# A change to a kernel

A Trainium2 kernel in raw Bass. Each change is traced through the code before it is run; then its result is given, and at the end why.

## The inputs

From the reference program:

~~~python
kernel_name = 'mk_gnn_ffn_d1_gnn_r32_ab21f8'
~~~

The reference program's inputs, by name, type and shape:

~~~text
x: float32 [3125, 256]
src: int32 [50000]
dst: int32 [50000]
L0_gnn_eps: float32 [1]
L0_gnn_W1: float32 [256, 512]
L0_gnn_b1: float32 [512]
L0_gnn_W2: float32 [512, 256]
L0_gnn_b2: float32 [256]
L0_gnn_gamma: float32 [256]
L0_gnn_beta: float32 [256]
L0_ffn_router_w: float32 [32, 256]
L0_ffn_router_b: float32 [32]
L0_ffn_W1: float32 [32, 256, 64]
L0_ffn_b1: float32 [32, 64]
L0_ffn_W2: float32 [32, 64, 256]
L0_ffn_b2: float32 [32, 256]
~~~

## The kernel

This version passes the check below. Parts that the changes do not touch are left out, as marked.

~~~python
from contextlib import ExitStack
import concourse.bass as bass
from concourse import mybir
ALU = mybir.AluOpType
ACT = mybir.ActivationFunctionType
AX = mybir.AxisListType
F32 = mybir.dt.float32
F16 = mybir.dt.float16
I32 = mybir.dt.int32
P = 128
LN_EPS = 1e-5
BN_EPS = 1e-5
WSCALE = 256.0
HSCALE = 16.0
W_BOUND = 120.0
H_BOUND = 2000.0
XSCALE = 2048.0
EPART = 125
W = 5
QUAD = 4
BPS = 2 * QUAD
STEPS = 10
GN = STEPS * BPS * W
SLOTS = 8
SPARE_ROWS = SLOTS * P
def ceil_div(a, b):
    return -(-a // b)
def chained(eng, sem):
    count = [0]
    def link(ins):
        count[0] += 1
        ins.then_inc(sem, 1)
        eng.wait_ge(sem, count[0])
    return link
def rsqrt(link, vec, r, root, var, t):
    link(vec.reciprocal(r, root))
    link(vec.scalar_tensor_tensor(out=t, in0=r, scalar=-0.5, in1=var, op0=ALU.mult, op1=ALU.mult))
    link(vec.tensor_tensor(t, t, r, ALU.mult))
    link(vec.scalar_tensor_tensor(out=r, in0=t, scalar=1.5, in1=r, op0=ALU.add, op1=ALU.mult))
def gnn_moe_kernel(nc, x, src, dst, eps, gw1, gb1, gw2, gb2, gamma, beta, rw, rb, ew1, eb1, ew2, eb2, out):
    N, D = x.shape
    E = src.shape[0]
    H = gw1.shape[1]
    NE, _, EH = ew1.shape
    T = ceil_div(N, P)
    LAST = N - (T - 1) * P
    KD = D // P
    KH = H // P
    EK = E // EPART
    GROUPS = ceil_div(N, GN)
    NP = GROUPS * GN
    BLOCKS = NP // W
    BC = ceil_div(BLOCKS, P)
    Z = T * W
    ZP = Z + 1
    CHUNKS = (N + NE * (P - 1)) // P
    TPP = T // (STEPS // 2)
    XG = 5
    XT = T // XG
    assert NP == T * P and D == 2 * P and EPART * EK == E and T % XG == 0 and QUAD * ZP <= 512
    DW = D + 1
    by_expert = nc.dram_tensor("by_expert", [CHUNKS * P, DW], F32, kind="Internal").ap()
    top = ExitStack()
    def sb(name, shape, dt, ctx=top):
        return ctx.enter_context(nc.sbuf_tensor(name, shape, dt))
    def psum(name, shape, dt, ctx):
        return ctx.enter_context(nc.psum_tensor(name, shape, dt))
    def sem(name, ctx):
        return ctx.enter_context(nc.semaphore(name))
    with top:
        ident = sb("ident", [P, P], F32)
        ones16 = sb("ones16", [P, P], F16)
        xt = sb("xt", [P, T, D], F32)
        xs = sb("xs", [P, T, DW], F32)
# ... lines 75 to 106 left out
        found = sb("found", [P, BC], F32, agg)
        dve, act_, pe_, pool_ = nc.vector, nc.scalar, nc.tensor, nc.gpsimd
        def gather_row(pool, c, gathered):
            for i, edges in enumerate((dst, src)):
                pool_.indirect_dma_start(
                    rows[:, c, i, :], None, edges.rearrange("(e a) -> e a", a=1),
                    bass.IndirectOffsetOnAxis(ap=idx[:, c:c + 1], axis=0)
                ).then_inc(gathered, 16)
        def turn_row(c, turned_ps):
            for i in range(2):
                last = pe_.transpose(turned_ps[:, i, c * P:(c + 1) * P], rowsf[:, c, i, :], ident[:])
            return last
        def unpack_rows(link, c0, c1, counted=None):
            n = (c1 - c0) * P
            s = slice(c0 * P, c1 * P)
            link(dve.tensor_scalar(ti[:, s], srcT[:, s], P - 1, None, ALU.bitwise_and))
            link(dve.tensor_copy(slo2[:, s], ti[:, s].unsqueeze(2).broadcast_to([P, n, 2])))
            link(dve.tensor_scalar(ti[:, s], srcT[:, s], P.bit_length() - 1, None, ALU.arith_shift_right))
            link(dve.tensor_tensor(f1[:, s], dstT[:, s], thr[:, s], ALU.subtract))
# ... lines 126 to 133 left out
            link(dve.scalar_tensor_tensor(out=f1[:, s], in0=f1[:, s], scalar=1.0, in1=f2[:, s],
                                          op0=ALU.add, op1=ALU.mult))
            link(dve.tensor_scalar(z2[:, s], f1[:, s].unsqueeze(2).broadcast_to([P, n, 2]), -1.0, None, ALU.add))
        BATCH = 4
        batches = [(t, min(BATCH, T - t)) for t in range(0, T, BATCH)]
        def turn_self(pe, i, selfT, self_turned, self_kept, xs_ready=None):
            t0, n = batches[i]
            if xs_ready is not None:
                pe.wait_ge(xs_ready, t0 + n)
            if i >= 1:
                pe.wait_ge(self_kept, KD * i)
            for k in range(KD):
                for j in range(n):
                    last = pe_.transpose(selfT[:, k, j * P:(j + 1) * P], xs[:, t0 + j, k * P:(k + 1) * P], ident[:])
            last.then_inc(self_turned, 1)
        def keep_self(act, i, selfT, self_turned, self_kept):
            t0, n = batches[i]
            act.wait_ge(self_turned, i + 1)
            for k in range(KD):
                act_.activation(hT[:, k, t0 * P:(t0 + n) * P], selfT[:, k, 0:n * P], ACT.Copy,
                                scale=selfw[:]).then_inc(self_kept, 1)
        class Pass:
            def __init__(self, tag, ctx):
                self.zoh = sb(f"zoh{tag}", [P, 2, BPS, ZP], F16, ctx)
                self.soh = sb(f"soh{tag}", [P, 2, BPS, P], F16, ctx)
                self.at = sb(f"at{tag}", [P, 2, T, GN], F16, ctx)
                self.build_ps = psum(f"build_ps{tag}", [P, 2, 2, 512], F32, ctx)
                self.h_ps = psum(f"h_ps{tag}", [P, 2, KD, 512], F32, ctx)
                names = ("onehots_ready", "built", "at_ready", "ax_done", "h_added")
                self.sems = [nc.alloc_semaphore(f"{n}{tag}") for n in names]
                self.s_oh, self.s_built, self.s_at, self.s_ax, self.s_h = self.sems
            def onehots(self, vec, step, u, wait):
                if wait:
                    vec.wait_ge(self.s_built, step - 1)
                for to, n, vals in ((self.zoh, ZP, z2), (self.soh, P, slo2)):
                    dve.tensor_tensor(
                        to[:, u].rearrange("p b (i two) -> p b i two", two=2),
                        iota16[:, 0:n].rearrange("p (i two) -> p i two", two=2).unsqueeze(1)
                        .broadcast_to([P, BPS, n // 2, 2]),
                        vals[:, bass.ds(step * BPS, BPS), :].unsqueeze(2).broadcast_to([P, BPS, n // 2, 2]),
                        ALU.is_equal).then_inc(self.s_oh, 1)
            def add(self, vec, g):
                vec.wait_ge(self.s_ax, g + 1)
                for k in range(KD):
                    cols = hT[:, k, g * GN:(g + 1) * GN]
                    dve.scalar_tensor_tensor(out=cols, in0=self.h_ps[:, g % 2, k, 0:GN], scalar=1.0 / XSCALE,
                                             in1=cols, op0=ALU.mult, op1=ALU.add).then_inc(self.s_h, 1)
            def vector_group(self, vec, g, self_kept=None):
                self.onehots(vec, g * STEPS, 0, g > 0)
                self.onehots(vec, g * STEPS + 1, 1, g > 0)
                if g == 2 and self_kept is not None:
                    vec.wait_ge(self_kept, KD * len(batches))
                if g >= 2:
                    self.add(vec, g - 2)
                with vec.Fori(1, STEPS // 2) as i:
                    self.onehots(vec, i * 2 + g * STEPS, 0, True)
                    self.onehots(vec, i * 2 + g * STEPS + 1, 1, True)
            def build(self, pe, step, u, wait):
                pe.wait_ge(self.s_oh, 2 * step + 2)
                if wait:
                    pe.wait_ge(self.s_at, 2 * step - 2)
                for b in range(BPS):
                    last = pe_.matmul(self.build_ps[:, u, b // QUAD, (b % QUAD) * ZP:(b % QUAD + 1) * ZP],
                                      self.soh[:, u, b, :], self.zoh[:, u, b, :], start=True, stop=True)
                last.then_inc(self.s_built, 1)
            def sums(self, g, t, start, stop):
                for k in range(KD):
                    for part in range(2):
                        last = pe_.matmul(
                            self.h_ps[:, g % 2, k, 0:GN],
                            xhl[:, bass.ds(t, 1), part, k * P:(k + 1) * P].rearrange("p a b -> p (a b)"),
                            self.at[:, g % 2, bass.ds(t, 1), :].rearrange("p a b -> p (a b)"),
                            start=start and part == 0, stop=stop and part == 1, skip_group_check=True)
                return last
            def pair(self, pe, g, i, first, final, split_ready=None, between=None):
# ... lines 209 to 225 left out
            def tensor_group(self, pe, g, split_ready=None):
                self.pair(pe, g, 0, True, False, split_ready)
                with pe.Fori(1, STEPS // 2 - 1) as i:
                    self.pair(pe, g, i, False, False, split_ready)
                self.pair(pe, g, STEPS // 2 - 1, False, True, split_ready)
            def keep(self, act, g, i, u):
                act.wait_ge(self.s_built, g * STEPS + 2 * i + u + 1)
                for q in range(2):
                    to = self.at[:, g % 2, :, bass.ds((2 * i + u) * BPS * W + q * QUAD * W, QUAD * W)]
                    fr = self.build_ps[:, u, q, 0:QUAD * ZP].rearrange("p (b z) -> p b z", z=ZP)[:, :, 0:Z]
                    act_.activation(to.rearrange("p t (b r) -> p b t r", r=W),
                                    fr.rearrange("p b (t r) -> p b t r", r=W), ACT.Copy).then_inc(self.s_at, 1)
            def scalar_group(self, act, g):
                if g >= 2:
                    act.wait_ge(self.s_ax, g - 1)
                with act.Fori(0, STEPS // 2) as i:
                    self.keep(act, g, i, 0)
                    self.keep(act, g, i, 1)
        with ExitStack() as ctx:
# ... lines 245 to 298 left out
            EARLY = 2
            def self_of(step):
                i = step - (STEPS - len(batches))
                return i if i >= 0 else None
            @block.sync
            def _(sp):
# ... lines 305 to 313 left out
                sp.dma_start(xt[0:LAST, T - 1, :], x[(T - 1) * P:N, :]).then_inc(s_x[XG - 1], 16)
                sp.dma_start(epsT[:], eps.rearrange("(a b) -> a b", a=1).broadcast_to([P, 1])).then_inc(s_eps, 16)
                for sbuf, dram in (
                    (w1[:], gw1.rearrange("(k p) h -> p k h", p=P)),
# ... lines 318 to 329 left out
            def _(pool):
                link = chained(pool, s_pool)
                pool_.iota(thr[:], [[W, BC * P]], base=0, channel_multiplier=0,
                           allow_small_or_imprecise_dtypes=True).then_inc(s_const, 1)
                pool_.memset(ones16[:], 1.0).then_inc(s_const, 1)
                pool_.memset(xt[:, T - 1, :], 0.0).then_inc(s_tail, 1)
                pool_.iota(thrc[:], [[W * P, BC]], base=0, channel_multiplier=W,
# ... lines 337 to 358 left out
            def _(pe):
                pe.wait_ge(s_hb, 1)
                pe.wait_ge(s_const, 3)
                for c in range(BC):
                    last = pe_.matmul(counts_ps[:, c:c + 1], heads_below[:, c * P:(c + 1) * P],
                                      ones16[0:EPART, 0:1], start=True, stop=True)
                last.then_inc(s_hc, 1)
                pe.wait_ge(s_late, 3)
# ... lines 367 to 371 left out
                def between(step):
                    if self_of(step) is not None:
                        turn_self(pe, self_of(step), selfT, s_selfT, s_self, s_xs)
# ... lines 375 to 380 left out
                pe.wait_ge(one.s_at, 2 * STEPS * GROUPS)
                pe_.matmul(one.build_ps[0:1, 0, 0, 0:1], foundp[:], ones32[:], start=True, stop=True)\
                   .then_inc(s_sum, 1)
                one.tensor_group(pe, GROUPS)
            @block.scalar
            def _(act):
                def keep_row(c):
                    act.wait_ge(s_rows[c], 32)
                    act_.activation(rowsf[:, c], rows[:, c], ACT.Copy).then_inc(s_rowsf, 1)
                    act.wait_ge(s_turned, c + 1)
                    s = slice(c * P, (c + 1) * P)
                    act_.activation(dstT[:, s], turned_ps[:, 0, s], ACT.Copy).then_inc(s_turnedk, 1)
                    act_.activation(srcT[:, s], turned_ps[:, 1, s], ACT.Copy).then_inc(s_turnedk, 1)
                def split(g):
                    act.wait_ge(s_xs, (g + 1) * XT)
                    act_.activation(xhl[:, g * XT:(g + 1) * XT, 0, :], xs[:, g * XT:(g + 1) * XT, 0:D],
                                    ACT.Copy).then_inc(s_hi, 1)
# ... lines 398 to 416 left out
            def _(vec):
                link = chained(vec, s_dve)
                def split_weights(j):
# ... lines 420 to 426 left out
                    elif what == 1:
                        vec.wait_ge(s_split, i + 1)
                        dve.scalar_tensor_tensor(out=lo, in0=w, scalar=WSCALE, in1=hi, op0=ALU.mult,
                                                 op1=ALU.subtract)
                    else:
                        for h in range(2):
                            dve.bn_stats(wst[:, 2 * i + h, :], w[:, h * (n // 2):(h + 1) * (n // 2)])
                def group_stats(g):
                    vec.wait_ge(s_x[g], 16 if g < XG - 1 else 32)
                    for t in range(g * XT, (g + 1) * XT):
                        dve.bn_stats(stats[:, t, :], xt[:, t, :]).then_inc(s_stats, 1)
# ... lines 438 to 466 left out
                def layernorm(a, b):
                    for t in range(a, b):
                        dve.tensor_scalar(xs[:, t, 0:D], xt[:, t, :], mv[:, t, 0:1], rstd[:, t:t + 1],
                                          ALU.subtract, ALU.mult).then_inc(s_xs, 1)
# ... lines 471 to 503 left out
        with nc.If(everything != E):
# ... lines 505 to 511 left out
                def _(pe):
                    for i in range(len(batches)):
                        turn_self(pe, i, selfT, s_selfT, s_self)
                @block.scalar
                def _(act):
                    for i in range(len(batches)):
                        keep_self(act, i, selfT, s_selfT, s_self)
                @block.vector
                def _(vec):
                    dve.memset(wanted[:], 0.0)
                    dve.memset(idx[:], 0)
                    dve.memset(counted[:], 1.0)
                @block.gpsimd
                def _(pool):
                    pool_.iota(edge_id[:], [[0, 1]], base=0, channel_multiplier=1,
                               allow_small_or_imprecise_dtypes=True)
            s_rows = nc.alloc_semaphore("rows_gathered_g")
            with nc.Fori(0, ceil_div(E, P)) as i:
                with ExitStack() as ctx:
                    turned_ps = psum("turned_ps_g", [P, 2, 1024], F32, ctx)
                    s_rowsf = nc.alloc_semaphore("rows_as_float_g")
                    s_turned = nc.alloc_semaphore("rows_turned_g")
                    s_dve = nc.alloc_semaphore("vector_chain_g")
                    with nc.Block() as block:
                        @block.gpsimd
                        def _(pool):
                            for c in range(BC):
                                gather_row(pool, c, s_rows)
                            pool.wait_ge(s_rows, (i + 1) * 32 * BC)
                        @block.tensor
                        def _(pe):
                            pe.wait_ge(s_rowsf, 1)
                            for c in range(BC):
                                last = turn_row(c, turned_ps)
                            last.then_inc(s_turned, 1)
                        @block.vector
                        def _(vec):
# ... lines 549 to 555 left out
                            link(dve.tensor_scalar(wanted[:], wanted[:], float(P), None, ALU.add))
                            link(dve.tensor_scalar(idx[:], wanted[:].broadcast_to([P, BC]), float(E - P), None,
                                                   ALU.min))
                            link(dve.tensor_scalar(skipped[:], wanted[:], float(E - P), 0.0, ALU.subtract, ALU.max))
# ... lines 560 to 566 left out
                        def _(vec):
                            for g in range(GROUPS):
                                again.vector_group(vec, g)
                            again.add(vec, GROUPS - 2)
                            again.add(vec, GROUPS - 1)
                        @block.tensor
                        def _(pe):
                            for g in range(GROUPS + 1):
                                again.tensor_group(pe, g)
                        @block.scalar
                        def _(act):
                            for g in range(GROUPS):
                                again.scalar_group(act, g)
# ... lines 580 to 584 left out
        EWC = KD * EH + D + 2
        ew = sb("ew", [P, NE, EWC], F32)
        C1, C2 = KD * EH, KD * EH + D
        with ExitStack() as ctx:
# ... lines 589 to 619 left out
            def _(pool):
                pool_.iota(nobody[:].rearrange("p (r i) -> p r i", i=SLOTS), [[0, CHUNKS // SLOTS], [P, SLOTS]], base=N,
                           channel_multiplier=1).then_inc(s_zeros, 1)
                pool_.memset(zeros[:], 0.0).then_inc(s_zeros, 1)
                pool.wait_ge(s_zeros, 2)
                pool_.memset(ew[EH:P, :, C1:EWC], 0.0).then_inc(s_ew0, 1)
                pool.wait_ge(s_ew0, 1)
                pool_.memset(ew[0:EH, :, C2:EWC], 0.0).then_inc(s_ew0, 1)
            @block.sync
            def _(sp):
# ... lines 630 to 636 left out
                pages_of = by_expert.rearrange("(c p) d -> p c d", p=P)
                sp.dma_start(pages_of[:, :, 0:D], zeros[:].unsqueeze(1).broadcast_to([P, CHUNKS, D]))\
                  .then_inc(s_zeroed, 16)
                sp.dma_start(pages_of[:, :, D], nobody[:].bitcast(F32), allow_slow_non_contiguous=True).then_inc(s_zeroed, 16)
                sp.dma_start(out[N:N + SPARE_ROWS, :].rearrange("(c p) d -> p c d", p=P),
                             zeros[:].unsqueeze(1).broadcast_to([P, SLOTS, D])).then_inc(s_zeroed, 16)
                sp.wait_ge(s_ew, 64)
                sp.wait_ge(s_zeroed, 48)
            PRODUCTS = ((0, 0), (0, 1), (1, 0))
            @block.tensor
            def _(pe):
                def up(g, u, wait):
                    pe.wait_ge(s_hlo, g + 1)
                    for m in range(KH):
                        if wait:
                            pe.wait_ge(s_relu, (g - 1) * KH + m + 1)
                        for k in range(KD):
                            for i, (a, b) in enumerate(PRODUCTS):
                                last = pe_.matmul(up_ps[:, m, 0:GN], w1s[:, a, k, m * P:(m + 1) * P],
                                                  hs[:, u, b, k, :], start=(k == 0 and i == 0),
                                                  stop=(k == KD - 1 and i == 2))
                        last.then_inc(s_up, 1)
                def down(g, u, wait):
                    if wait:
                        pe.wait_ge(s_kept, (g - 1) * KD)
                    for f in range(KD):
                        for m in range(KH):
                            if f == 0:
                                pe.wait_ge(s_hidlo, g * KH + m + 1)
                            for i, (a, b) in enumerate(PRODUCTS):
                                last = pe_.matmul(down_ps[:, u, f, 0:GN], w2s[:, a, m, f * P:(f + 1) * P],
                                                  hids[:, u, b, m, :], start=(m == 0 and i == 0),
                                                  stop=(m == KH - 1 and i == 2))
                        last.then_inc(s_down, 1)
# ... lines 671 to 682 left out
                pe.wait_ge(s_broken, 1)
                pe_.matmul(up_ps[0:1, 0, 0:1], brokenp[:], ones32[:], start=True, stop=True).then_inc(s_over, 1)
                down(GROUPS - 1, 1, True)
            @block.scalar
            def _(act):
                def high(g, u, wait):
                    if wait:
                        act.wait_ge(s_up, (g - 1) * KH)
                    act_.activation(hs[:, u, 0], hT[:, :, bass.ds(g * GN, GN)], ACT.Copy,
                                    scale=HSCALE).then_inc(s_hhi, 1)
# ... lines 693 to 696 left out
                    def high_part(m):
                        act.wait_ge(s_relu, g * KH + m + 1)
                        act_.activation(hids[:, u, 0, m, :], hid[:, u, m, :], ACT.Copy,
                                        scale=HSCALE).then_inc(s_hidhi, 1)
# ... lines 701 to 722 left out
            def _(vec):
                link = chained(vec, s_dve)
                def low(g, u):
                    vec.wait_ge(s_hhi, g + 1)
                    dve.scalar_tensor_tensor(out=hs[:, u, 1], in0=hT[:, :, bass.ds(g * GN, GN)], scalar=HSCALE,
                                             in1=hs[:, u, 0], op0=ALU.mult, op1=ALU.subtract).then_inc(s_hlo, 1)
                    for k in range(KD):
                        dve.bn_stats(hst[:, bass.ds(g * KD + k, 1), :].rearrange("p a b -> p (a b)"),
                                     hT[:, k, bass.ds(g * GN, GN)]).then_inc(s_stat, 1)
                def low_hid(g, u):
                    for m in range(KH):
                        vec.wait_ge(s_hidhi, g * KH + m + 1)
                        dve.scalar_tensor_tensor(out=hids[:, u, 1, m, :], in0=hid[:, u, m, :], scalar=HSCALE,
                                                 in1=hids[:, u, 0, m, :], op0=ALU.mult,
                                                 op1=ALU.subtract).then_inc(s_hidlo, 1)
                def keep(g, u, n):
                    for f in range(KD):
                        vec.wait_ge(s_down, g * KD + f + 1)
                        dve.tensor_scalar(yT[:, f, bass.ds(g * GN, GN)], down_ps[:, u, f, 0:GN],
                                          1.0 / (WSCALE * HSCALE), b2[:, f:f + 1], ALU.mult,
                                          ALU.add).then_inc(s_kept, 1)
                    for f in range(KD):
                        vec.wait_ge(s_kept, g * KD + f + 1)
                        dve.bn_stats(bstats[:, f, bass.ds(g, 1), :].rearrange("p a b -> p (a b)"),
                                     yT[:, f, bass.ds(g * GN, n)]).then_inc(s_stat, 1)
                def check_bounds():
                    NH = GROUPS * KD
# ... lines 750 to 762 left out
                    )):
                        to = breaks[:, 0:n[0] * (n[1] if len(n) > 1 else 1)]
                        if len(n) > 1:
                            to = to.rearrange("p (a b) -> p a b", b=n[1])
# ... lines 767 to 792 left out
        with nc.If(breaches != 0):
            nc.all_engine_barrier()
            with ExitStack() as ctx:
# ... lines 796 to 805 left out
                def _(pe):
                    def up(g, wait):
                        for m in range(KH):
                            if wait:
                                pe.wait_ge(s_relu, (g - 1) * KH + m + 1)
                            for k in range(KD):
                                last = pe_.matmul(up_ps[:, m, 0:GN], w1[:, k, m * P:(m + 1) * P],
                                                  hT[:, k, bass.ds(g * GN, GN)], start=(k == 0), stop=(k == KD - 1))
                            last.then_inc(s_up, 1)
                    def down(g, u, wait):
                        if wait:
                            pe.wait_ge(s_kept, (g - 1) * KD)
                        for f in range(KD):
                            for m in range(KH):
                                if f == 0:
                                    pe.wait_ge(s_relu, g * KH + m + 1)
                                last = pe_.matmul(down_ps[:, u, f, 0:GN], w2[:, m, f * P:(f + 1) * P],
                                                  hid[:, u, m, :], start=(m == 0), stop=(m == KH - 1))
                            last.then_inc(s_down, 1)
# ... lines 825 to 839 left out
                    def relu(g, u, wait):
                        if wait:
                            act.wait_ge(s_down, (g - 1) * KD)
                        for m in range(KH):
                            act.wait_ge(s_up, g * KH + m + 1)
                            act_.activation(hid[:, u, m, :], up_ps[:, m, 0:GN], ACT.Relu,
                                            bias=b1[:, m:m + 1]).then_inc(s_relu, 1)
# ... lines 847 to 852 left out
                def _(vec):
                    def keep(g, u, n):
                        for f in range(KD):
                            vec.wait_ge(s_down, g * KD + f + 1)
                            dve.tensor_scalar(yT[:, f, bass.ds(g * GN, GN)], down_ps[:, u, f, 0:GN], b2[:, f:f + 1],
                                              None, ALU.add).then_inc(s_kept, 1)
                        for f in range(KD):
                            vec.wait_ge(s_kept, g * KD + f + 1)
                            dve.bn_stats(bstats[:, f, bass.ds(g, 1), :].rearrange("p a b -> p (a b)"),
                                         yT[:, f, bass.ds(g * GN, n)]).then_inc(s_stat, 1)
# ... lines 863 to 866 left out
                    keep(GROUPS - 1, 1, N - (GROUPS - 1) * GN)
        onehot = sb("onehot", [P, T, NE], F16)
        row = sb("row", [P, T], I32)
        expert = sb("expert", [1, CHUNKS], I32)
        LB = 5
        NB = T // LB
        BN_ = LB * P
        HB = BN_ // 2
        UNITS = ceil_div(LB, 2)
        def unit_tiles(u):
            b, j = divmod(u, UNITS)
            return b * LB + 2 * j, min(2, LB - 2 * j)
        with ExitStack() as ctx:
# ... lines 880 to 898 left out
            upper = sb("upper", [P, P], F16, ctx)
            before = sb("before", [P, T + 1, NE], F16, ctx)
            picked = sb("picked", [P, 3, LB, NE], F32, ctx)
            per_token = sb("per_token", [P, 3, LB], F32, ctx)
# ... lines 903 to 926 left out
            m_ps = psum("m_ps", [P, 512], F32, ctx)
            pick_ps = m_ps[:, 0:3 * LB * NE].rearrange("p (a t e) -> p a t e", a=3, e=NE)
            count_ps = m_ps[0:NE, 480:481]
            page_ps = m_ps[0:NE, 484:485]
# ... lines 931 to 933 left out
            s_dve = sem("bn_chain", ctx)
# ... lines 935 to 952 left out
            s_oh = sem("onehot_ready", ctx)
            s_bef = sem("before_ready", ctx)
            s_count = sem("tokens_counted", ctx)
            s_new = sem("new_pages_known", ctx)
            s_first = sem("first_new_page_done", ctx)
            s_shift = sem("shifts_ready", ctx)
            s_shiftb = sem("shifts_broadcast", ctx)
            s_owned = sem("owned_ready", ctx)
# ... lines 961 to 963 left out
            s_id = sem("token_numbers_set", ctx)
            s_sum1 = sem("x1_stored", ctx)
            block = ctx.enter_context(nc.Block())
            @block.sync
            def _(sp):
                for b in range(NB):
                    sp.wait_ge(s_x1, (b + 1) * UNITS)
                    t0, t1 = b * LB, min((b + 1) * LB, T - 1)
                    sp.dma_start(out[t0 * P:t1 * P, :].rearrange("(t p) d -> p t d", p=P), xt[:, t0:t1, :])\
                      .then_inc(s_sum1, 16)
                sp.dma_start(out[(T - 1) * P:N, :], xt[0:LAST, T - 1, :]).then_inc(s_sum1, 16)
                sp.wait_ge(s_sum1, 16 * (NB + 1))
            @block.gpsimd
            def _(pool):
                pool_.iota(xs[:, :, D:DW].bitcast(I32), [[P, T], [1, 1]], base=0, channel_multiplier=1)\
                     .then_inc(s_id, 1)
                pool.wait_ge(s_id, 1)
                for to, pattern, base, mult in (
                    (down32[:], [[-1, NE]], NE, 0),
                    (full_at[:], [[P, T + 1]], 0, 0),
                    (page_id[:], [[1, CHUNKS]], 0, 0),
                    (eid[:], [[0, 1]], 0, 1),
                ):
                    pool_.iota(to, pattern, base=base, channel_multiplier=mult,
                               allow_small_or_imprecise_dtypes=True).then_inc(s_c, 1)
                pool_.affine_select(out=valid[:], in_=ones16[:, 0:NE], compare_op=ALU.is_gt, fill=0.0, base=LAST,
                                    pattern=[[0, NE]], channel_multiplier=-1).then_inc(s_c, 1)
                pool_.affine_select(out=upper[:], in_=ones16[:], compare_op=ALU.is_gt, fill=0.0, base=0,
                                    pattern=[[1, P]], channel_multiplier=-1).then_inc(s_c, 1)
                pool_.memset(ones_e[:], 1.0).then_inc(s_c, 1)
                pool_.memset(pages[:, 0:1], 0.0).then_inc(s_c, 1)
                pool_.memset(shifts[:, 0, 0:1], 0.0).then_inc(s_c, 1)
                pool_.memset(page_e[:], float(P)).then_inc(s_c, 1)
                pool.wait_ge(s_c, 10)
                pool_.affine_select(out=upper32[:], in_=ones_e[:], compare_op=ALU.is_gt, fill=0.0,
                                    base=0, pattern=[[1, NE]], channel_multiplier=-1).then_inc(s_c, 1)
                pool_.memset(before[:, 0, :], 0.0).then_inc(s_bef, 1)
                def count(b):
                    pool.wait_ge(s_oh, b + 1)
                    for t in range(b * LB, (b + 1) * LB):
                        pool.wait_ge(s_bef, t + 1)
                        pool_.tensor_tensor(before[:, t + 1, :], before[:, t, :], onehot[:, t, :],
                                            ALU.add).then_inc(s_bef, 1)
                def dispatch(b):
                    pool.wait_ge(s_row, b + 1)
                    for t in range(b * LB, (b + 1) * LB):
                        n = P if t < T - 1 else LAST
                        pool_.indirect_dma_start(
                            by_expert, bass.IndirectOffsetOnAxis(ap=row[0:n, t:t + 1], axis=0),
                            xs[0:n, t, :], None).then_inc(s_disp, 16)
                for b in range(NB - 1):
                    count(b)
                    if b >= 1:
                        dispatch(b - 1)
                dispatch(NB - 2)
                count(NB - 1)
                dispatch(NB - 1)
                pool.wait_ge(s_disp, 16 * T)
            @block.tensor
            def _(pe):
                def turn_y(u):
                    t0, n = unit_tiles(u)
                    pe.wait_ge(s_bn, KD * (u // UNITS) + 1 if u < UNITS else KD * (u // UNITS + 1) - 1)
                    if u < UNITS:
                        pe.wait_ge(s_bn0, 1)
                    if u >= 2:
                        pe.wait_ge(s_x1, u - 1)
                    for i in range(n):
                        for k in range(KD):
                            last = pe_.transpose(y_ps[:, u % 2, (i * KD + k) * P:(i * KD + k + 1) * P],
                                                 yT[:, k, (t0 + i) * P:(t0 + i + 1) * P], ident[:])
                    last.then_inc(s_yT, 1)
                def turn_x(u):
                    t0, n = unit_tiles(u)
                    pe.wait_ge(s_xn, t0 + n)
                    if u >= 2:
                        pe.wait_ge(s_xTk, u - 1)
                    for i in range(n):
                        for k in range(KD):
                            last = pe_.transpose(x_ps[:, u % 2, (i * KD + k) * P:(i * KD + k + 1) * P],
                                                 xs[:, t0 + i, k * P:(k + 1) * P], ident[:])
                    last.then_inc(s_xT, 1)
                def logits(b, i):
                    pe.wait_ge(s_xTk, b * UNITS + ceil_div((i + 1) * HB, 2 * P))
                    if b >= 1:
                        pe.wait_ge(s_lk, b)
                    for k in range(KD):
                        last = pe_.matmul(l_ps[:, i, 0:HB], rwT[:, k, :], xT[:, b % 2, k, i * HB:(i + 1) * HB],
                                          start=(k == 0), stop=(k == KD - 1))
                    if i == 1:
                        last.then_inc(s_l, 1)
                def turn_logits(b):
                    pe.wait_ge(s_lk, b + 1)
                    if b >= 1:
                        pe.wait_ge(s_oh, b)
                    for j in range(LB):
                        last = pe_.transpose(lt_ps[:, j * NE:(j + 1) * NE], lT[:, b % 2, j * P:(j + 1) * P],
                                             ident[0:NE, 0:NE])
                    last.then_inc(s_lT, 1)
                def count_tokens(b):
                    pe.wait_ge(s_oh, b + 1)
                    pe.wait_ge(s_bef, b * LB + 1)
                    if b >= 1:
                        pe.wait_ge(s_row, b)
                    pe_.matmul(count_ps, before[:, b * LB, :], ones16[:, 0:1], start=True, stop=False,
                               skip_group_check=True)
                    for t in range(b * LB, (b + 1) * LB):
                        last = pe_.matmul(count_ps, onehot[:, t, :], ones16[:, 0:1], start=False,
                                          stop=(t == (b + 1) * LB - 1), skip_group_check=True)
                    last.then_inc(s_count, 1)
                def first_new_page(b):
                    pe.wait_ge(s_new, b + 1)
                    pe_.matmul(page_ps, ones_e[:], pages[:, b:b + 1], start=True, stop=False, skip_group_check=True)
                    pe_.matmul(page_ps, upper32[:], new[:, b:b + 1], start=False, stop=True,
                               skip_group_check=True).then_inc(s_first, 1)
                def rank_and_shifts(b):
                    ts = slice(b * LB, (b + 1) * LB)
                    pe.wait_ge(s_bef, (b + 1) * LB)
                    pe.wait_ge(s_shift, b + 1)
                    pe_.matmul(pick_ps[:, 0], upper[:], onehot[:, ts, :], start=True, stop=False,
                               skip_group_check=True)
                    pe_.matmul(pick_ps[:, 0], ones16[:], before[:, ts, :], start=False, stop=False,
                               skip_group_check=True)
                    for i in range(3):
                        last = pe_.matmul(pick_ps[:, i], page_e[:],
                                          shift_diag[:, i, :].unsqueeze(1).broadcast_to([NE, LB, NE]),
                                          start=(i > 0), stop=True, skip_group_check=True)
                    last.then_inc(s_shiftb, 1)
                pe.wait_ge(s_c, 11)
                for u in range(UNITS):
                    turn_y(u)
                for b in range(NB):
                    ahead = range((b + 1) * UNITS, (b + 2) * UNITS) if b + 1 < NB else ()
                    for u in ahead[:-1]:
                        turn_y(u)
                    for u in range(b * UNITS, (b + 1) * UNITS):
                        turn_x(u)
                    if b >= 1:
                        count_tokens(b - 1)
                    for u in ahead[-1:]:
                        turn_y(u)
                    logits(b, 0)
                    if b == NB - 1:
                        first_new_page(b - 1)
                    logits(b, 1)
                    if b == NB - 1:
                        rank_and_shifts(b - 1)
                    turn_logits(b)
                    if 1 <= b < NB - 1:
                        first_new_page(b - 1)
                        rank_and_shifts(b - 1)
                count_tokens(NB - 1)
                first_new_page(NB - 1)
                rank_and_shifts(NB - 1)
                pe.wait_ge(s_row, NB)
                pe.wait_ge(s_owned, 1)
                pe_.matmul(total_ps, pages[:, NB:NB + 1], ones_e[:, 0:1], start=True, stop=True,
                           skip_group_check=True)
                pe_.matmul(expert_ps, eid[:], owned[:], start=True, stop=True, skip_group_check=True)\
                   .then_inc(s_exp, 1)
            @block.scalar
            def _(act):
                act.wait_ge(s_varB, 1)
                act_.activation(rootB[:], varB[:], ACT.Sqrt).then_inc(s_rootB, 1)
                act.wait_ge(s_scale, 1)
                def apply_bn(b):
                    for k in range(1 if b == 0 else KD):
                        cols = yT[:, k, b * BN_:(b + 1) * BN_]
                        act_.activation(cols, cols, ACT.Identity, bias=shiftB[:, k:k + 1],
                                        scale=scaleB[:, k:k + 1]).then_inc(s_bn, 1)
                def root(b):
                    act.wait_ge(s_var2, b + 1)
                    act_.activation(root2[:, b * LB:(b + 1) * LB], var2[:, b * LB:(b + 1) * LB],
                                    ACT.Sqrt).then_inc(s_root2, 1)
                def normalise(b):
                    act.wait_ge(s_r2, b + 1)
                    for t in range(b * LB, (b + 1) * LB):
                        act_.activation(xs[:, t, 0:D], xt[:, t, :], ACT.Identity, bias=nmr2[:, t:t + 1],
                                        scale=rstd2[:, t:t + 1]).then_inc(s_xn, 1)
                def keep_x(b):
                    for u in range(b * UNITS, (b + 1) * UNITS):
                        t0, n = unit_tiles(u)
                        act.wait_ge(s_xT, u + 1)
                        if b >= 2:
                            act.wait_ge(s_l, b - 1)
                        cols = xT[:, b % 2, :, (t0 - b * LB) * P:(t0 - b * LB + n) * P]
                        act_.activation(cols.rearrange("p k (i n) -> p i k n", n=P),
                                        x_ps[:, u % 2, 0:n * D].rearrange("p (i k n) -> p i k n", k=KD, n=P),
                                        ACT.Copy).then_inc(s_xTk, 1)
                def keep_logits(b):
                    act.wait_ge(s_l, b + 1)
                    if b >= 2:
                        act.wait_ge(s_lT, b - 1)
                    act_.activation(lT[:, b % 2, :].rearrange("p (i n) -> p i n", i=2), l_ps[:, :, 0:HB],
                                    ACT.Identity, bias=rbT[:]).then_inc(s_lk, 1)
# ... lines 1159 to 1173 left out
            def _(vec):
# ... lines 1175 to 1187 left out
                def residual(b):
                    def stats_of(u):
                        t0, n = unit_tiles(u)
                        vec.wait_ge(s_x1, u + 1)
                        for t in range(t0, t0 + n):
                            dve.bn_stats(st2[:, t, :], xt[:, t, :]).then_inc(s_st2, 1)
# ... lines 1194 to 1205 left out
                    vec.wait_ge(s_mv2, (b + 1) * LB)
                    ts = slice(b * LB, (b + 1) * LB)
                    dve.tensor_scalar(var2[:, ts], mv2[:, ts, 1], LN_EPS, None, ALU.add).then_inc(s_var2, 1)
                def rstd_of(b):
                    ts = slice(b * LB, (b + 1) * LB)
                    vec.wait_ge(s_root2, b + 1)
                    rsqrt(link, dve, rstd2[:, ts], root2[:, ts], var2[:, ts], tmp2[:, ts])
                    dve.scalar_tensor_tensor(out=nmr2[:, ts], in0=mv2[:, ts, 0], scalar=-1.0, in1=rstd2[:, ts],
                                             op0=ALU.mult, op1=ALU.mult).then_inc(s_r2, 1)
                def choose_start(b):
                    vec.wait_ge(s_lT, b + 1)
                    lg = lt_ps[:, 0:LB * NE].rearrange("p (t e) -> p t e", e=NE)
                    link(dve.tensor_reduce(lmax[:], lg, AX.X, ALU.max))
                    link(dve.tensor_tensor(is_max[:], lg, lmax[:].unsqueeze(2).broadcast_to([P, LB, NE]),
                                           ALU.is_ge))
                def choose(b):
                    down = down32[:].unsqueeze(1).broadcast_to([P, LB, NE])
                    link(dve.tensor_tensor(is_max[:], is_max[:], down, ALU.mult))
                    link(dve.tensor_reduce(lfirst[:], is_max[:], AX.X, ALU.max))
                    hits = dve.tensor_tensor(onehot[:, b * LB:(b + 1) * LB, :], down,
                                             lfirst[:].unsqueeze(2).broadcast_to([P, LB, NE]), ALU.is_equal)
                    if b < NB - 1:
                        hits.then_inc(s_oh, 1)
                    else:
                        link(hits)
                        dve.tensor_tensor(onehot[:, T - 1, :], onehot[:, T - 1, :], valid[:],
                                          ALU.mult).then_inc(s_oh, 1)
                def new_pages(b):
                    vec.wait_ge(s_count, b + 1)
                    link(dve.tensor_scalar(full[:], full_at[:], count_ps, 0.0, ALU.is_lt, ALU.add,
                                           accum_out=pages[:, b + 1:b + 2]))
                    dve.tensor_tensor(new[:, b:b + 1], pages[:, b + 1:b + 2], pages[:, b:b + 1],
                                      ALU.subtract).then_inc(s_new, 1)
                def shifts_of(b):
                    vec.wait_ge(s_first, b + 1)
                    old, limit, change = (shifts[:, b, i:i + 1] for i in range(3))
                    link(dve.tensor_tensor(new_shift[:, b:b + 1], page_ps, pages[:, b:b + 1], ALU.subtract))
                    link(dve.tensor_tensor(limit, old, pages[:, b:b + 1], ALU.add))
                    link(dve.tensor_tensor(change, new_shift[:, b:b + 1], old, ALU.subtract))
                    dve.tensor_tensor(shift_diag[:], ident[0:NE, 0:NE].unsqueeze(1).broadcast_to([NE, 3, NE]),
                                      shifts[:, b, :].unsqueeze(2).broadcast_to([NE, 3, NE]), ALU.mult)\
                       .then_inc(s_shift, 1)
                    link(dve.scalar_tensor_tensor(out=moved[:, b:b + 1], in0=new[:, b:b + 1], scalar=0.0,
                                                  in1=change, op0=ALU.is_gt, op1=ALU.mult))
                    link(dve.tensor_tensor(shifts[:, b + 1, 0:1], old, moved[:, b:b + 1], ALU.add))
                def place(b):
                    vec.wait_ge(s_shiftb, b + 1)
                    ts = slice(b * LB, (b + 1) * LB)
                    link(dve.tensor_tensor(picked[:], pick_ps, onehot[:, ts, :].unsqueeze(1)
                                           .broadcast_to([P, 3, LB, NE]), ALU.mult))
                    link(dve.tensor_reduce(per_token[:], picked[:], AX.X, ALU.add))
                    shifted, limit, change = (per_token[:, i, :] for i in range(3))
                    link(dve.tensor_tensor(beyond[:], shifted, limit, ALU.is_ge))
                    link(dve.tensor_tensor(beyond[:], beyond[:], change, ALU.mult))
                    dve.tensor_tensor(row[:, ts], shifted, beyond[:], ALU.add).then_inc(s_row, 1)
                vec.wait_ge(s_c, 11)
                residual(0)
# ... lines 1263 to 1283 left out
                link(dve.tensor_tensor(new_end[:], first_new[:], new[:], ALU.add))
                page = page_id[:].unsqueeze(1).broadcast_to([NE, NB, CHUNKS])
                link(dve.tensor_tensor(from_first[:], page, first_new[:].unsqueeze(2)
                                       .broadcast_to([NE, NB, CHUNKS]), ALU.is_ge))
                link(dve.tensor_tensor(to_end[:], page, new_end[:].unsqueeze(2).broadcast_to([NE, NB, CHUNKS]),
                                       ALU.is_lt))
                link(dve.tensor_tensor(from_first[:], from_first[:], to_end[:], ALU.mult))
# ... lines 1291 to 1295 left out
        PARTS = 4
        PART = SLOTS // PARTS
        WS = 4
        FIRST = ceil_div(NE, SLOTS) * SLOTS + SLOTS
        assert CHUNKS % SLOTS == 0 and FIRST < CHUNKS
        def run_pages(p0, p1, tag, ctx):
            NPG = p1 - p0
            RC = NPG // SLOTS
# ... lines 1304 to 1324 left out
            def _(pool):
                pool_.memset(hg[EH:EH + 1], 1.0).then_inc(s_one, 1)
                for q in range(p1 - p0):
                    i = q % SLOTS
                    pool.wait_ge(s_dk, 2 * (q + 1))
                    pool_.indirect_dma_start(
                        out, bass.IndirectOffsetOnAxis(ap=ids[:, i:i + 1], axis=0), og[:, i, :], None,
                        compute_op=ALU.add
                    ).then_inc(s_st[i], 16)
                for s in s_st:
                    pool.wait_ge(s, 16 * RC)
            @block.sync
            def _(sp):
                def load(r, h, later):
                    if later:
                        sp.wait_ge(s_dk, (r * SLOTS + (h + 1) * PART - SLOTS) * 2)
                    sp.dma_start(xg[:, h * PART:(h + 1) * PART, :],
                                 by_expert.rearrange("(q p) d -> p q d", p=P)
                                 [:, bass.ds(r * SLOTS + p0 + h * PART, PART), :]).then_inc(s_in[h], 16)
                for h in range(PARTS):
                    load(0, h, False)
                with sp.Fori(1, RC) as r:
                    for h in range(PARTS):
                        load(r, h, True)
            @block.tensor
            def _(pe):
                def turn(c, i, later):
                    if i % PART == 0:
                        pe.wait_ge(s_in[i // PART], (c - i) * (16 // SLOTS) + 16)
                    if later or i >= 2:
                        pe.wait_ge(s_tk, c - 1)
                    for k in range(KD):
                        last = pe_.transpose(t_ps[:, i % 2, k * P:(k + 1) * P],
                                             xg[:, i, 0:D].rearrange("p (d k) -> p k d", k=KD)[:, k, :], ident[:])
                    last.then_inc(s_t, 1)
                def up(c, i, later):
                    pe.wait_ge(s_tk, c + 1)
                    pe.wait_ge(s_wc, c + 1)
                    if later or i >= 2:
                        pe.wait_ge(s_uk, c - 1)
                    for k in range(KD):
                        last = pe_.matmul(u_ps[0:EH, i % 2, 0:P], wc[:, i % WS, k * EH:(k + 1) * EH],
                                          xgT[:, i % 2, k, :], start=(k == 0), stop=(k == KD - 1))
                    last.then_inc(s_u, 1)
                def down(c, i, later):
                    pe.wait_ge(s_uk, c + 1)
                    if later or i >= 2:
                        pe.wait_ge(s_dk, (c - 1) * 2)
                    pe_.matmul(d_ps[:, i % 2, 0:D], hg[:, i % 2, :], wc[0:EH + 1, i % WS, C1:C2], start=True,
                               stop=True).then_inc(s_d, 1)
                turn(0, 0, False)
# ... lines 1376 to 1393 left out
                def keep_turned(c, i, later):
                    act.wait_ge(s_t, c + 1)
                    if later or i >= 2:
                        act.wait_ge(s_u, c - 1)
                    act_.activation(xgT[:, i % 2].rearrange("p k n -> p (k n)"), t_ps[:, i % 2, 0:KD * P],
                                    ACT.Copy).then_inc(s_tk, 1)
                def relu(c, i, later):
                    act.wait_ge(s_u, c + 1)
                    if later or i >= 2:
                        act.wait_ge(s_d, c - 1)
                    act_.activation(hg[0:EH, i % 2, :], u_ps[0:EH, i % 2, 0:P], ACT.Relu,
                                    bias=wc[0:EH, i % WS, C2:C2 + 1]).then_inc(s_uk, 1)
# ... lines 1406 to 1417 left out
                def experts_of(r):
                    return nc.values_load_multi_w_load_instructions(
                        expert[0:1, bass.ds(r * WS + p0, WS)], engines=[mybir.EngineType.DVE], min_val=0,
                        max_val=NE - 1, skip_runtime_bounds_check_because="an expert is always one of the NE")[1]
                def fetch(e, c, i, later):
                    if later or i >= WS:
                        vec.wait_ge(s_d, c - WS + 1)
                    dve.tensor_copy(wc[:, i % WS, :], ew[:, bass.ds(e, 1), :].rearrange("p a n -> p (a n)"))\
                       .then_inc(s_wc, 1)
                def keep(c, i, later):
                    vec.wait_ge(s_d, c + 1)
                    if later:
                        vec.wait_ge(s_st[i], (c - i) * (16 // SLOTS))
                    dve.tensor_scalar(og[:, i, :], d_ps[:, i % 2, 0:D], 0.0, None, ALU.max).then_inc(s_dk, 1)
                    dve.tensor_copy(ids[:, i:i + 1], xg[:, i, D:DW].bitcast(I32)).then_inc(s_dk, 1)
# ... lines 1433 to 1438 left out
                def round_of(r):
                    for i in range(SLOTS):
                        if i % WS == 0:
                            es_ = experts_of(r * (SLOTS // WS) + i // WS)
                        fetch(es_[i % WS], r * SLOTS + i, i, True)
                        keep(r * SLOTS + i - 2, (i - 2) % SLOTS, True)
# ... lines 1445 to 1456 left out
_INS = ["x", "src", "dst", "L0_gnn_eps", "L0_gnn_W1", "L0_gnn_b1", "L0_gnn_W2", "L0_gnn_b2", "L0_gnn_gamma",
        "L0_gnn_beta", "L0_ffn_router_w", "L0_ffn_router_b", "L0_ffn_W1", "L0_ffn_b1", "L0_ffn_W2", "L0_ffn_b2"]
def kernel(**inputs):
# ... lines 1460 to 1465 left out
    for name in _INS:
        a = _np.ascontiguousarray(inputs[name])
        arrays[f"in_{name}_dram"] = a
        args.append(nc.dram_tensor(f"in_{name}_dram", a.shape, _mybir.dt.from_np(a.dtype), kind="ExternalInput").ap())
    nodes, width = arrays["in_x_dram"].shape
    args.append(nc.dram_tensor("out_dram", (nodes + SPARE_ROWS, width), _mybir.dt.float32,
# ... lines 1472 to 1476 left out
~~~

## The check

Each version is built for the chip and then run in the instruction-level simulator with its race detector on. The run must end, and the outputs must be finite and agree with the reference within bounds. A version can fail by a data race, a semaphore race, a deadlock, NaN or inf, wrong values, a read of memory that it has not written, or a refusal by the build. The simulator fills memory that was never written with NaN and refuses most reads of bytes that still belong to an earlier tile.

## Change 1, to the kernel above

~~~diff
--- before.py
+++ after.py
@@ -1016,7 +1016,6 @@
                     if b >= 1:
                         dispatch(b - 1)
                 dispatch(NB - 2)
-                count(NB - 1)
                 dispatch(NB - 1)
                 pool.wait_ge(s_disp, 16 * T)
             @block.tensor
@@ -1078,12 +1077,23 @@
                                skip_group_check=True).then_inc(s_first, 1)
                 def rank_and_shifts(b):
                     ts = slice(b * LB, (b + 1) * LB)
-                    pe.wait_ge(s_bef, (b + 1) * LB)
-                    pe.wait_ge(s_shift, b + 1)
+                    if b < NB - 1:
+                        pe.wait_ge(s_bef, (b + 1) * LB)
+                        pe.wait_ge(s_shift, b + 1)
                     pe_.matmul(pick_ps[:, 0], upper[:], onehot[:, ts, :], start=True, stop=False,
                                skip_group_check=True)
-                    pe_.matmul(pick_ps[:, 0], ones16[:], before[:, ts, :], start=False, stop=False,
-                               skip_group_check=True)
+                    if b < NB - 1:
+                        pe_.matmul(pick_ps[:, 0], ones16[:], before[:, ts, :], start=False, stop=False,
+                                   skip_group_check=True)
+                    else:
+                        pe_.matmul(pick_ps[:, 0], ones16[:],
+                                   before[:, b * LB, :].unsqueeze(1).broadcast_to([P, LB, NE]), start=False,
+                                   stop=False, skip_group_check=True)
+                        for j in range(LB - 1):
+                            pe_.matmul(pick_ps[:, 0, j + 1:LB], ones16[:],
+                                       onehot[:, b * LB + j, :].unsqueeze(1).broadcast_to([P, LB - 1 - j, NE]),
+                                       start=False, stop=False, skip_group_check=True)
+                        pe.wait_ge(s_shift, b + 1)
                     for i in range(3):
                         last = pe_.matmul(pick_ps[:, i], page_e[:],
                                           shift_diag[:, i, :].unsqueeze(1).broadcast_to([NE, LB, NE]),
~~~

### Trace

1. The diff, hunk by hunk.
- Hunk 1, GpSimd: removes `count(NB - 1)`. With it go `pool.wait_ge(s_oh, NB)`, LB waits on `s_bef`, LB writes of `before[:, t + 1, :]` and LB increments of `s_bef`.
- Hunk 2a, TensorE, `rank_and_shifts`: the waits on `s_bef` and `s_shift` at the head now apply only for `b < NB - 1`.
- Hunk 2b: for the last batch, one matmul of a broadcast `before[:, b * LB, :]` and LB - 1 matmuls of broadcast `onehot` tiles into `pick_ps[:, 0, j + 1:LB]`, in bank `m_ps`. `pe.wait_ge(s_shift, b + 1)` follows them.

2. Sizes. `NP == T * P`, `NP = GROUPS * GN`, `GN = 10 * 8 * 5 = 400`, so T is a multiple of 25. `QUAD * ZP <= 512` gives `5T + 1 <= 128`, so T = 25, NB = 5, LB = 5. `FIRST < CHUNKS` with `CHUNKS % 8 == 0` and `3 * LB * NE <= 480` fit NE = 32: CHUNKS = (N + 4064) // 128 = 56 for N from 3104 to 3200, and FIRST = 40. Then `pick_ps` is columns 0..479 of `m_ps`, `count_ps` column 480, `page_ps` column 484. All lie in one bank.

3. Is a wait on `s_bef` left unmet? The memset gives 1. `count(0)` to `count(3)` give 20 more, ending at 21 instead of 26. `count_tokens(b)` waits for `b * LB + 1`: 1, 6, 11, 16, 21. `rank_and_shifts(b)` for b = 0..3 waits for 5, 10, 15, 20. The wait for 25 is removed. Every printed wait stays within 21, and rows `before[:, 21..25]` are no longer written. `rank_and_shifts(3)` reads rows 15..19 and the new matmul reads row 20, written by `count(3)` at t = 19. Row 20 is covered by the wait for 21 in `count_tokens(4)`, earlier in the TensorE stream. That function also waits for `s_oh` 5, which covers `onehot[:, 20..24]`.

4. GpSimd neighbours. The stream is now `dispatch(3)`, `dispatch(4)`. `dispatch(4)` waits for `s_row` 5, raised by `place(4)`. That follows `choose(4)` on VectorE, so the dropped `s_oh` wait adds nothing. The `s_disp` total stays 16 * 25.

5. Arithmetic. `before[:, 20 + i] = before[:, 20] + onehot[:, 20] + ... + onehot[:, 19 + i]`. The new code adds `before[:, 20]` to tiles 0..4. j = 0 adds tile 20 to slots 1..4 (columns 32..159), and j = 3 adds tile 23 to slot 4 (columns 128..159). Slot 4 receives 20, 21, 22, 23, the same sum. Operands are F16 in SBUF with K = 128. The moving shapes [P, 5, 32] down to [P, 1, 32] match the outputs, at most 160 columns. A zero step in a middle dimension of a moving operand is an element step within the partition and leaves dim 0 intact.

6. Written-bits. The Trainium skill, PSUM — Partial Sum Buffer, states that a first matmul clears the bits of the whole bank on the quadrants it writes, then sets those of its own columns. The `upper` matmul has `start=True`, 128 partitions, columns 0..159. All five added matmuls have `start=False` inside columns 0..159 and accumulate. The i = 0 `page_e` matmul adds there too. The i = 1, 2 starts come afterwards and clear only bits. The values hold.

7. What did `pe.wait_ge(s_shift, b + 1)` order at the head of the function? The chain for b = 4:
- TensorE `first_new_page(4)` writes `page_ps` and raises `s_first` to 5.
- VectorE `shifts_of(4)` waits for `s_first` 5, then runs `link(dve.tensor_tensor(new_shift[:, b:b + 1], page_ps, pages[:, b:b + 1], ALU.subtract))`. This reads `m_ps[0:32, 484]`, partitions 0..31.
- Two more linked operations follow, then the `shift_diag` write raises `s_shift` to 5.
Before the change, the wait kept every write of `rank_and_shifts(4)` into `m_ps` behind that read. It ordered the bank as well as `shift_diag`.

8. After the change. The TensorE stream is `count_tokens(NB - 1)`, `first_new_page(NB - 1)`, `rank_and_shifts(NB - 1)`, printed with nothing between them. For b = 4 the function has no wait before the `upper` matmul. Six matmuls, writing `m_ps[0:128, 0:160]` or part of it, follow the matmul that raises `s_first`. The last wait TensorE passed is `s_new` 5, raised in `new_pages(4)`, before `shifts_of(4)` can begin. VectorE in turn waits only for `s_first` 5, which fires before those six matmuls finish. No semaphore places the read of column 484 before or after them. The read is released by the end of the `page_ps` matmul; the six matmuls follow that matmul in the TensorE stream with no wait.

9. Do disjoint columns close it? The bytes differ: columns 0..159 against column 484. The bank is the same, since `m_ps` is [P, 512] F32, 2 KiB per partition, and partitions 0..31 are in both accesses. The same page of the Trainium skill states that a TensorE write and a VectorE read on one bank and quadrant collide even at disjoint columns, with an error status and wrong data for the reader. It says to guard by bank and quadrant, not by address. This is raw Bass, so no wait is inserted automatically. The conflict stands as a data race on `m_ps`.

10. Other accesses to the bank. `new_pages(4)` reads `count_ps` under `link` before `s_new` rises to 5, and `first_new_page(4)` waits for that. `place(3)` reads `pick_ps` under `link` before `s_row` 4, which `count_tokens(4)` awaits. `place(4)` waits for `s_shiftb` 5, attached to the last matmul, and MATMULs complete in program order. `shift_diag` is still read after the moved wait for `s_shift` 5. Batches 0..3 keep both waits, `rank_and_shifts(3)` included.

11. Deadlock. TensorE loses a wait and moves another later. `s_shift` 5 depends on `s_first` 5, issued before the moved wait, so no cycle forms. The VectorE call order and the definitions of `total_ps` and `expert_ps` are left out; the verdict does not use them.

12. Weighing. Semaphore counts, reads of `before`, shapes and sums all close in steps 3 to 6 and 10. One fault remains: the six unguarded TensorE writes to `m_ps` against the VectorE read of `page_ps` in `shifts_of(4)`. The missing order exists on every schedule. The data at column 484 itself is untouched, so values would agree if the check followed bytes only, which is the remaining way to a pass. The forecast is a reported PSUM bank conflict in the last batch.

Verdict before the run: it fails with a data race (chance of passing: 20 in 100).

### Result

The version failed with a data race.

~~~text
PsumBankConflict: PSUM bank conflict (core 0): DVE READ(m_ps) and the earlier PE WRITE(m_ps) both use PSUM bank 7, partitions 0-31, and nothing orders them: the earlier instruction is PE instruction #2102 and engine DVE is only synchronized with PE instructions through #2096.
Prior Instruction I-9258 :  PE Matmult out=[dt.float32@m_ps_set+128:[[512, 128], [1, 32]]] in=[dt.float16@onehot_set+736:[[800, 128], [1, 32]], dt.float16@ones16_set:[[128, 128], [1, 128]]] start_tensor_calc=False stop_tensor_calc=False tile_size=(128, 128) tile_position=(0, 0) 
Current Instruction I-9717 : DVE TensorTensor wait:S[first_new_page_done]>=5 out=[dt.float32@new_shift_set+4:[[5, 32], [1, 1]]] in=[dt.float32@m_ps_set+484:[[512, 32], [1, 1]], dt.float32@pages_set+4:[[6, 32], [1, 1]]] op=AluOpType.subtract  update:S[bn_chain]++1
~~~

## Trying a fix

Steps 7 to 9 found it: PE #2102 is an added `onehot` matmul into `m_ps`, DVE is ordered only through #2096, and I-9717 is the `page_ps` read. `s_shift` must be awaited before the first `pick_ps` write; the deferred wait is the faulty line.

~~~diff
--- before.py
+++ after.py
@@ -1080,5 +1080,5 @@
                     if b < NB - 1:
                         pe.wait_ge(s_bef, (b + 1) * LB)
-                        pe.wait_ge(s_shift, b + 1)
+                    pe.wait_ge(s_shift, b + 1)
                     pe_.matmul(pick_ps[:, 0], upper[:], onehot[:, ts, :], start=True, stop=False,
                                skip_group_check=True)
@@ -1094,5 +1094,4 @@
                                        onehot[:, b * LB + j, :].unsqueeze(1).broadcast_to([P, LB - 1 - j, NE]),
                                        start=False, stop=False, skip_group_check=True)
-                        pe.wait_ge(s_shift, b + 1)
                     for i in range(3):
                         last = pe_.matmul(pick_ps[:, i], page_e[:],
~~~

For b = 4 the wait for `s_shift` 5 now precedes every write to `pick_ps`. VectorE raises it after the linked read of `page_ps`, so the bank has one user at a time. `s_first` 5 is issued earlier, so no cycle forms. The GpSimd `count(NB - 1)` stays removed and the TensorE sums stay. The remaining risk is a second fault in left-out lines, such as a reader of the unwritten rows of `before`, which seems small. Chance of passing: 93 in 100.

The patched version passed the check.

The run confirms that the restored wait removes the conflict, and the check found no second fault; the patched version was not run on a chip. It is a cure, with some order to spare: the six matmuls also wait for `limit`, `change` and `shift_diag`, which gives up their early start. The change's new sums and the dropped `count(NB - 1)` stay. So the try's "must be awaited" is stricter than needed for `s_shift`: a signal raised on completion of the `new_shift` read and awaited before the first `pick_ps` write would order the bank, and the wait for `s_shift` could then stay before the `page_e` matmuls.

## Why change 1 failed

By the Trainium skill, PSUM — Partial Sum Buffer, two engines may not use one bank and quadrant at the same time, even at disjoint columns. Before the change, `pe.wait_ge(s_shift, b + 1)` at the head held every `pick_ps` write behind the linked read of `page_ps`. By that page a chip is harmed when the accesses overlap, with status 1004 and possibly a wrong `new_shift`.

The trace in hindsight. Steps 7 to 9 decided it and hold: the wait named for `shift_diag` had also guarded the bank.

Step 2 inferred NE = 32 from a fit; the message bears it out, since the `onehot` row of 800 elements is T × NE. Step 4's "follows `choose(4)` on VectorE" leaned on left-out call order, but the wait for `s_oh` 5 in `count_tokens(4)` gives that order.

The message settles step 12's doubt: the check reports an unordered use of a shared bank even where the bytes differ. The patched version keeps the new sums and the removal of `count(NB - 1)`, which supports steps 3 to 6 in the simulator only.

To carry over. When a wait is moved later or removed in raw Bass, list every access by another engine to the same PSUM bank and quadrant that the wait ordered, not only the operand it was named for. Views such as `pick_ps` and `page_ps`, cut from one 512-column tile and sharing a quadrant, need an order between two engines even at disjoint columns.
